# A change to a kernel

A Trainium2 kernel in raw Bass. Each change is traced through the code before it is run; then its result is given, and at the end why.

## The inputs

From the reference program:

~~~python
kernel_name = 'mk_xattn_ffn_d2_seqx_r4_3b4068'
~~~

The reference program's inputs, by name, type and shape:

~~~text
x: float32 [4, 512, 512]
ctx_1024: float32 [4, 512, 256]
fside_BxSx2_0: float32 [4, 512, 2]
L0_xattn_in_proj_w: float32 [512, 256]
L0_xattn_conv_w: float32 [512, 4]
L0_xattn_conv_b: float32 [512]
L0_xattn_x_proj_w: float32 [48, 512]
L0_xattn_dt_proj_w: float32 [512, 16]
L0_xattn_dt_proj_b: float32 [512]
L0_xattn_A_log: float32 [512, 16]
L0_xattn_D: float32 [512]
L0_ffn_weight: float32 [512, 512]
L0_ffn_scale: float32 [512]
L0_ffn_expert_masks: float32 [32, 512, 512]
L0_ffn_router_w: float32 [32, 512]
L1_xattn_Wq: float32 [512, 512]
L1_xattn_Wkv: float32 [256, 1024]
L1_xattn_Wout: float32 [512, 512]
L1_xattn_bout: float32 [512]
L1_ffn_gate_up_packed: int32 [2816, 64]
L1_ffn_gate_up_scales: float16 [4, 2816]
L1_ffn_down_packed: int32 [512, 176]
L1_ffn_down_scales: float16 [11, 512]
~~~

## The kernel

This version passes the check below. Parts that the changes do not touch are left out, as marked.

~~~python
import math
from contextlib import ExitStack
from dataclasses import dataclass
import concourse.bass as bass
from concourse import mybir
F32 = mybir.dt.float32
F16 = mybir.dt.float16
I32 = mybir.dt.int32
U32 = mybir.dt.uint32
ALU = mybir.AluOpType
ACT = mybir.ActivationFunctionType
AX = mybir.AxisListType
P = 128
B, S, D = 4, 512, 512
NT = S // P
TILES = B * NT
DT = D // P
# ... lines 18 to 20 left out
        self.eng, self.sem, self.n = eng, sem, 0
# ... lines 22 to 25 left out
    def wait(self, n=None):
        self.eng.wait_ge(self.sem, self.n if n is None else n)
    def link(self, ins):
        self.mark(ins)
        self.wait()
class Space:
    def __init__(self, nc, ctx, tag):
        self.nc, self.ctx, self.tag, self.sems = nc, ctx, tag, []
    def sb(self, name, shape, dt=F32):
        return self.ctx.enter_context(self.nc.sbuf_tensor(f"{self.tag}_{name}", shape, dt))
    def ps(self, name, shape, dt=F32):
        return self.ctx.enter_context(self.nc.psum_tensor(f"{self.tag}_{name}", shape, dt))
    def sem(self, name):
        s = self.ctx.enter_context(self.nc.semaphore(f"{self.tag}_{name}"))
        self.sems.append(s)
        return s
    def clear(self):
        nc = self.nc
        engines = (nc.sync, nc.tensor, nc.scalar, nc.vector, nc.gpsimd)
# ... lines 45 to 54 left out
def stage_ssm(nc, X, ident, scratch, ins):
    DC, CK = 4, 2
    DR, DS = 16, 16
    PAD = DC - 1
    W = 2
    HALVES = DT // W
    PER = HALVES * DS
# ... lines 62 to 70 stand in the diff
        ctxP = sb("ctxP", [P, B, CK, S + PAD])
        w_tap = sb("w_tap", [P, DC, CK, D])
        w_xp = sb("w_xp", [P, DT, DR + 2 * DS])
        w_dt = sb("w_dt", [DR, D])
        par = sb("par", [P, DT, DC + 3])
        negA = sb("negA", [P, DT, DS])
        skip = sb("skip", [P, DT, P])
        acc = sb("acc", [P, DT, S])
        u = sb("u", [P, 2, DT, S])
        du = sb("du", [P, 2, DT, S])
        delta = sb("delta", [P, 2, DT, S])
# ... lines 82 to 92 left out
        psI = ps("psI", [P, 2, S])
# ... lines 94 to 98 left out
        ctx_in = [sem(f"ctx_in{i}") for i in range(B)]
# ... lines 100 to 104 left out
        abs_done, relu_done, e_done, l_done, delta_done, du_done, z_done = (sem(n) for n in (
# ... lines 106 to 112 left out
        def steps(b, hh):
            return b * HALVES + hh + 1
# ... lines 115 to 131 left out
        with nc.Block() as block:
# ... lines 133 to 151 left out
            def _(pe):
                def convolve(nb, m):
                    e, i = divmod(m, DC * CK)
                    k, c = divmod(i, CK)
                    if i == 0:
# ... lines 157 to 163 stand in the diff
                        mm.then_inc(inproj, 1)
                def project_states(nb):
                    for e in range(DT):
                        pe.wait_ge(u_done, DT * nb + (e + 1 if nb == 0 and e >= 2 else max(e + 1, 2) if nb == 0 else DT))
                        mm = nc.tensor.matmul(psI[0:DR + 2 * DS, 0, :], w_xp[:, e, :], u[:, nb % 2, e, :], start=(e == 0), stop=(e == DT - 1))
                    mm.then_inc(xdbl_ps, 1)
# ... lines 170 to 176 stand in the diff
                        pe.wait_ge(y_done, W * half + w + 1)
                        for t in range(NT):
                            mm = nc.tensor.transpose(psY[:, w, t * P:(t + 1) * P], yo[:, w, t * P:(t + 1) * P], ident[:])
                        mm.then_inc(turned, 1)
                pe.wait_ge(ctx_in[0], 16)
# ... lines 182 to 191 left out
                for g, b, hh, n in passes():
                    j = hh * DS + n
                    half = b * HALVES + hh
                    if n == 0:
                        if half >= 1:
                            turn(half - 1)
                        for w in range(W):
                            if half >= 1:
# ... lines 200 to 217 stand in the diff
                        elif whole(g):
                            pe.wait_ge(hC_both, wholes(g + 1))
# ... lines 220 to 224 left out
            def _(act):
# ... lines 226 to 233 left out
                def gate_z(nb, t):
                    act.wait_ge(ln_done, 1)
                    nc.scalar.activation(zs[:, nb % 2, t, :], X4[:, nb, t, :], ACT.Silu, scale=rstd[:, nb * NT + t, :],
                                         bias=shift[:, nb * NT + t, :]).then_inc(z_done, 1)
                def keep_states(nb):
                    act.wait_ge(xdbl_ps, nb + 1)
                    if nb >= 1:
                        act.wait_ge(bc_out, 16 * nb)
                    nc.scalar.activation(xdbl[:], psI[0:DR + 2 * DS, 0, :], ACT.Copy).then_inc(xdbl_sb, 1)
                def send_states(nb):
                    act.wait_ge(xdbl_sb, nb + 1)
                    act.dma_start(scratch[nb], xdbl[DR:, :]).then_inc(bc_out, 16)
# ... lines 246 to 252 stand in the diff
                    nc.scalar.activation(part, part, ACT.Exp, scale=-1.0).then_inc(e_done, 1)
                    act.wait_ge(e_done, steps(nb, hh))
                    nc.scalar.activation(part, part, ACT.Ln, bias=1.0).then_inc(l_done, 1)
                act.dma_start(w_in, ins["in_proj_wT"].rearrange("(c p) e -> p c e", p=P)).then_inc(w_loaded, 16)
                act.dma_start(par[:], ins["channels"].rearrange("(c p) k -> p c k", p=P)).then_inc(par_in, 16)
# ... lines 258 to 271 left out
                for g, b, hh, n in passes():
# ... lines 273 to 275 left out
                    for w in range(W):
# ... lines 277 to 283 left out
                        nc.scalar.activation(dA[:, q % RA, :], delta[:, b % 2, e, :], ACT.Exp, scale=negA[:, e, n:n + 1]).then_inc(dA_done, 1)
                    if j == 1:
                        for e in range(W, DT):
                            split_step(b, e)
# ... lines 288 to 301 stand in the diff
                            keep_states(b + 1)
                            send_states(b + 1)
# ... lines 304 to 309 left out
            def _(pool):
# ... lines 311 to 320 left out
                def project(g):
                    pool.wait_ge(h_done, W * (g + 1))
                    if g >= RC:
                        pool.wait_ge(summed, W * (g - RC + 1))
                    nc.gpsimd.tensor_tensor(hC[:, 1, g % RC, :], dBu[:, g % RB, 1, :], BC[:, g % RING, 1, :], ALU.mult).then_inc(hC_done[1], 1)
# ... lines 326 to 332 left out
                for g in range(TOTAL):
                    if g + LEAD < TOTAL:
                        weigh_states(*order[g + LEAD])
                    if not whole(g):
                        project(g)
            @block.vector
            def _(dve):
                chain = Tally(dve, own)
# ... lines 341 to 348 stand in the diff
                    part = slice(hh * W, (hh + 1) * W)
                    nc.vector.tensor_tensor(du[:, nb % 2, part, :], delta[:, nb % 2, part, :], u[:, nb % 2, part, :], ALU.mult).then_inc(du_done, 1)
# ... lines 351 to 363 left out
                def project(g, w):
                    dve.wait_ge(h_done, W * g + w + 1)
                    if g >= RC:
                        dve.wait_ge(summed, W * (g - RC) + w + 1)
                    nc.vector.tensor_tensor(hC[:, w, g % RC, :], dA[:, (W * g + w) % RA, :], BC[:, g % RING, 1, :],
                                            ALU.mult).then_inc(hC_both if w else hC_done[0], 1)
                def gate_y(half):
                    b, hh = divmod(half, HALVES)
# ... lines 372 to 377 left out
                def add_results(half):
                    b, hh = divmod(half, HALVES)
# ... lines 380 to 400 left out
                for g, b, hh, n in passes():
# ... lines 402 to 405 left out
                    for w in range(W):
# ... lines 407 to 409 left out
                        nc.vector.tensor_tensor_scan(h, dA[:, q % RA, :], dBu[:, g % RB, w, :], 0.0, ALU.mult, ALU.add).then_inc(h_done, 1)
                    project(g, 0)
                    if whole(g):
                        project(g, 1)
                    if half >= 1 and n == 0:
# ... lines 415 to 427 stand in the diff
                            add_delta(b + 1, 0)
                        if j == 28:
                            weigh_u(b + 1, 0)
                gate_y(B * HALVES - 1)
                add_results(B * HALVES - 1)
# ... lines 433 to 435 left out
def make_identity(nc, tiles, sems):
# ... lines 437 to 445 left out
def stage_experts(nc, X, ident, ident16, gate, scratch, row_sems, shared, ahead, ins):
# ... lines 447 to 449 left out
    NW, SLOTS, XR = 21, 4, 4
    EARLY, SECOND = 6, 10
    SPARE = NW - TILES
    LAST = TILES - NT
    rows, results = scratch
    fetched, returned, mask_in = row_sems
    NS = len(mask_in)
    with ExitStack() as ctx:
        sp_ = Space(nc, ctx, "moe")
        sb, ps, sem = sp_.sb, sp_.ps, sp_.sem
        XP = sb("XP", [P, TILES, D])
        XST = sb("XST", [P, TILES, 2 * DT, P], F16)
        W = sb("W", [P, NW, DT * D], F16)
# ... lines 463 to 465 left out
        ctx0, Wkv, keys_in = ahead
# ... lines 467 to 495 left out
        psO = ps("psO", [P, SLOTS, D])
# ... lines 497 to 499 left out
        psT = psO[:, 0:2]
# ... lines 501 to 520 left out
        before = spare[:, 5632:5632 + TILES * E].rearrange("p (t e) -> p t e", e=E)
        psI = psO[:, 2, 0:TILES]
# ... lines 523 to 525 left out
        loaded, tern_in, consts, mv_done, rooted, xn_done, hi_done, lo_done = (sem(n) for n in (
# ... lines 527 to 529 left out
        cum, ranked, pos_done, tables, parts, evac, zeroed = (sem(n) for n in (
            "cum", "ranked", "pos_done", "tables", "parts", "evac", "zeroed"))
# ... lines 532 to 539 left out
        with nc.Block() as block:
# ... lines 541 to 784 left out
            def _(pe):
# ... lines 786 to 792 left out
                def score(b):
# ... lines 794 to 853 left out
def stage_attention(nc, X, ident, ident16, gate, results, ahead, late, ins):
    H, HD = 32, 16
    CK = 2
    AXES, HALF = 2, HD // 4
    FQ = AXES * HALF
    HW = 4 * HD
    NPAIR = H // 2
    HV = HD + 1
    G, NG = 4, H // 4
    SCALE = HD ** -0.5
    PI = math.pi
    NP_ = 4
# ... lines 866 to 868 left out
    with ExitStack() as ctx:
        a_ = Space(nc, ctx, "att")
        sb = a_.sb
        Wq = sb("Wq", [P, DT, D])
        ctx0, Wkv, keys_in = ahead
        freq = sb("freq", [P, FQ])
        ctxT = (ctx0, sb("ctx1", [P, CK, S]))
# ... lines 876 to 879 left out
        parts16 = sb("parts16", [P, 2, H, HW], F16)
        t_sin = sb("t_sin", [P, D])
        nm = sb("nm", [P, 3, NT, P], F16)
        pick = sb("pick", [P, 2, P], F16)
        stats = sb("stats", [P, TILES, 6])
        Pr = sb("Pr", [P, NP_, 2, S])
# ... lines 886 to 888 left out
        returned_to = (Pr[:, 2:4].rearrange("p i w s -> p (i w) s"), room[:, 0:NT * D].rearrange("p (t d) -> p t d", d=D),
                       room[:, NT * D:2 * NT * D].rearrange("p (t d) -> p t d", d=D),
                       words[:, 0:NT * D].bitcast(F32).rearrange("p (t d) -> p t d", d=D))
        back_in = [ctx.enter_context(nc.semaphore(f"att_back_in{k}")) for k in range(B)]
        wq_in, wout_in = (ctx.enter_context(nc.semaphore(f"att_{k}_in")) for k in ("wq", "wout"))
# ... lines 894 to 900 stand in the diff
        mx = sb("mx", [P, 3, NT, G])
        nmT = sb("nmT", [P, 3, S], F16)
        OT = sb("OT", [P, S])
        rec = sb("rec", [P, NT, G])
        ring = a_.ps("ring", [P, 3, S])
# ... lines 906 to 913 stand in the diff
        table4 = table[:].rearrange("p s w (b t) f -> p s w b t f", t=NT)
        KEYS = 1
# ... lines 916 to 922 stand in the diff
        PIECES = (("turn", 0), ("turn", 1), ("out", 0), ("out", 1), ("turn", 2), ("out", 2), ("out", 3), ("turn", 3),
                  ("out", 4), ("out", 5), ("out", 6), ("out", 7))
        def half(j):
            return slice(HW * (j % 2), HW * (j % 2) + HW)
# ... lines 927 to 933 stand in the diff
                return None
            return PIECES[slot // 4 * 3 + slot % 4]
        def steps():
            for s in range(-LEAD, STEPS + NT):
                yield s, divmod(s, NT), divmod(s + LEAD, NT)
# ... lines 939 to 952 left out
        for b in range(B):
# ... lines 954 to 956 left out
            order.extend(items)
        place = {item: r for r, item in enumerate(order)}
        marks = []
        def batch(b, ob, run):
# ... lines 961 to 968 stand in the diff
            h_turned, xo_done, o_proj, biased, added = (None if first else p_.sem(n) for n in ("h_turned", "xo_done", "o_proj", "biased", "added"))
            readded, rstd_done = (p_.sem(n) if first else None for n in ("readded", "rstd_done"))
            ORDER = KEYS_FIRST if first else MIXED
            dst = (QT, KT)
            if first:
                pos = OT[:, 2 * TILES * FQ:2 * TILES * FQ + TILES * AXES].rearrange("p (t a) -> p t a", a=AXES)
                ang, turns, turns_f = (x.rearrange("p (w t f) -> p w t f", w=2, t=TILES) for x in (
                    t_sin[:, 0:2 * TILES * FQ], t_sin[:, 2 * TILES * FQ:].bitcast(I32), OT[:, 0:2 * TILES * FQ]))
            pos_in, numbered, consts, mv_done, rooted, ang_done, sin_done = (p_.sem(n) if first else None for n in (
# ... lines 978 to 988 stand in the diff
                              v_proj=v_proj, rstd_done=rstd_done, consts=consts))
            def claim(pe, item):
                r = place[(b, *item)]
                if r >= 3:
                    of, kind, n = order[r - 3]
                    if kind == "proj":
                        pe.wait_ge(marks[of]["lo_done"], n + 1)
                    elif kind == "score":
                        pe.wait_ge(marks[of]["maxed"], n + 1)
# ... lines 998 to 1006 left out
            def project(pe, k):
                s, t = ORDER[k]
                rows = slice(t * P, (t + 1) * P)
                out = claim(pe, ("proj", k))
                if k == 0:
                    pe.wait_ge(ctx_in[b], 16)
                if first and k == 0:
                    pe.wait_ge(wkv_in, 16)
                if first and k == ORDER.index((0, 0)):
                    pe.wait_ge(wq_in, 16)
                if s == KEYS:
                    for c in range(CK):
                        mm = nc.tensor.matmul(out, ctxT[b % 2][:, c, rows], Wkv[:, c, 0:D], start=(c == 0), stop=(c == CK - 1))
                else:
                    pe.wait_ge(xT_done, t + 1)
                    for c in range(DT):
                        mm = nc.tensor.matmul(out, xT[:, c, rows], Wq[:, c, :], start=(c == 0), stop=(c == DT - 1))
                mm.then_inc(proj, 1)
            def on_sync(sp):
                def fetch_back(k):
                    sp.dma_start(returned_to[k], resT[:, k * NT:(k + 1) * NT, :]).then_inc(back_in[k], 16)
                if first:
# ... lines 1029 to 1035 left out
                    sp.dma_start(ctxT[1][:], ins["ctxT"][1].rearrange("(c p) s -> p c s", p=P)).then_inc(ctx_in[1], 16)
                if 1 <= b < B - 1:
                    sp.wait_ge(prev["proj"], LAST)
                    sp.wait_ge(prev["v_proj"], NT)
                    sp.dma_start(ctxT[(b + 1) % 2][:], ins["ctxT"][b + 1].rearrange("(c p) s -> p c s", p=P)).then_inc(ctx_in[b + 1], 16)
                if first:
                    sp.wait_ge(readded, TILES)
                else:
                    sp.wait_ge(late.gu_done, b)
                for k in range(PER):
# ... lines 1046 to 1055 stand in the diff
                    if t >= 2:
                        pe.wait_ge(xT_done, t - 1)
# ... lines 1058 to 1073 stand in the diff
                        if n == 0:
                            pe.wait_ge(prev["o_done"], NG)
                        for c in range(DT):
                            mm = nc.tensor.transpose(out[:, c * P:(c + 1) * P], heads[:, n, c * P:(c + 1) * P], ident[:])
                        mm.then_inc(h_turned, 1)
                    else:
                        t, w = divmod(n, 2)
                        if b == 1 and n == 0:
                            pe.wait_ge(wout_in, 32)
# ... lines 1083 to 1086 left out
                        mm.then_inc(o_proj, 1)
                def score(g, kt, n):
# ... lines 1089 to 1100 stand in the diff
                    mm.then_inc(nm_turned, 1)
                def key_scores(g, kt, pair):
                    i = (g * NT + kt) * 2 + pair
                    if kt == 0 and pair == 0:
                        pe.wait_ge(nmT_done, g + 1)
                    if first and i == 0:
# ... lines 1107 to 1113 stand in the diff
                        rows = half(w)
                        nc.tensor.matmul(psT[:, i % 2, w, :], KT[rows, g * G // 2 + pair, kt * P:(kt + 1) * P], QT[rows, g * G // 2 + pair, :], start=True, stop=False)
                    for w in (1 - pair, pair):
                        rows = half(w)
                        mm = nc.tensor.matmul(psT[:, i % 2, w, :], pick[rows, pair, :], nmT[rows, g % 3, :], start=False, stop=True)
# ... lines 1119 to 1128 left out
                def turn_results(g):
                    pe.wait_ge(ot_done, g + 1)
                    out = claim(pe, ("results", g))
                    for qt in range(NT):
                        mm = nc.tensor.transpose(out[:, qt * P:(qt + 1) * P], OT[:, qt * P:(qt + 1) * P], ident[:])
                    mm.then_inc(o_turned, 1)
                def project_first():
                    project(pe, 0)
                    project_values(0)
# ... lines 1138 to 1182 stand in the diff
                        score(m, mk, 0)
                    if here:
                        key_scores(g, kt, 0)
# ... lines 1186 to 1207 left out
            def on_scalar(act):
                def keep_turned(t):
                    act.wait_ge(turned, t + 1)
                    nc.scalar.activation(xT[:, :, t * P:(t + 1) * P], psX[:, t % 2, :].rearrange("p (c k) -> p c k", c=DT),
# ... lines 1212 to 1228 stand in the diff
                def send_maxima(g):
                    act.wait_ge(nm_turned, g + 1)
                    nc.scalar.activation(nmT[:, g % 3, :], bank(("maxima", g))[:, 0:S // 2].bitcast(F16), ACT.Copy).then_inc(nmT_done, 1)
                def keep_results(g):
                    act.wait_ge(av_done, NT * (g + 1))
                    if g >= 1:
                        act.wait_ge(o_turned, g)
                    elif b:
                        act.wait_ge(prev["o_turned"], NG)
                    nc.scalar.activation(OT[:], psO[:], ACT.Copy).then_inc(ot_done, 1)
                def keep_first():
                    act.wait_ge(ang_done, 1)
                    nc.scalar.activation(table[:, 1], ang, ACT.Sin).then_inc(sin_done, 1)
                    act.wait_ge(consts, 2)
                    keep_values(0)
                    high_parts(0)
                    keep_values(1)
# ... lines 1246 to 1284 stand in the diff
                    keep_next()
                for s, (g, kt), (m, mk) in steps():
                    for pair in range(2):
                        i = (g * NT + kt) * 2 + pair
                        if 0 <= g < NG:
                            act.wait_ge(st_done, i + 1)
                            if i >= NP_:
                                act.wait_ge(av_done, (i - NP_) // 2 + 1)
                            nc.scalar.activation(Pr[:, i % NP_], psT[:, i % 2], ACT.Exp).then_inc(exp_done, 1)
# ... lines 1294 to 1305 left out
            def on_vector(dve, chain):
# ... lines 1307 to 1311 left out
                def rotate(k):
# ... lines 1313 to 1317 left out
                    if k >= 1:
                        dve.wait_ge(rot_done, k)
                    elif b:
                        dve.wait_ge(prev["rot_done"], LAST)
                    chain.mark(nc.vector.tensor_tensor(t_sin[:].rearrange("p (h a w) -> p h a w", h=H, w=2), whole, sin, ALU.mult))
                    chain.link(nc.vector.tensor_tensor(whole, whole, cos, ALU.mult))
                    c2, s2 = (x.rearrange("p (a w) -> p a w", w=2) for x in (q, t_sin[:]))
                    chain.link(nc.vector.tensor_tensor(c2[:, :, 0], c2[:, :, 0], s2[:, :, 1], ALU.subtract))
# ... lines 1326 to 1332 stand in the diff
                    dve.wait_ge(biased, t + 1)
                    dve.wait_ge(o_proj, n + 1)
                    nc.vector.tensor_tensor(X4[:, ob, t, cols], X4[:, ob, t, cols], bank(("out", n))[:, 0:WIDE], ALU.add).then_inc(added, 1)
                def normalise(g):
# ... lines 1337 to 1340 left out
                    elif b:
                        dve.wait_ge(prev["o_done"], NG)
                    chain.link(nc.vector.reciprocal(rec[:], o[:, :, :, HD]))
                    if ob is not None and g == 0:
# ... lines 1345 to 1362 stand in the diff
                            chain.mark(nc.vector.bn_stats(stats[:, t, :], X[:, t, :]))
                    if g == NG - 1:
# ... lines 1365 to 1368 left out
                        nc.vector.tensor_scalar(mv[:, NT:, 1:2], mv[:, NT:, 1:2], LN_EPS, None, ALU.add).then_inc(mv_done, 1)
# ... lines 1370 to 1440 left out
                if first:
                    rotate_first()
# ... lines 1443 to 1461 stand in the diff
                        decode(g - NG + 2)
                    if first and kt == NT - 1:
                        row_stats(g)
            def on_gpsimd(pool):
                if first:
                    nc.gpsimd.iota(shift[:, 0:1], [[0, 1]], base=0, channel_multiplier=4).then_inc(numbered, 1)
                    nc.gpsimd.memset(V[:], 0.0).then_inc(consts, 1)
                    pool.wait_ge(consts, 1)
                    nc.gpsimd.memset(V[:, :, 0:H * HV].rearrange("p t (h e) -> p t h e", h=H)[:, :, :, HD:HV], 1.0).then_inc(consts, 1)
# ... lines 1471 to 1473 left out
                    pool.wait_ge(consts, 4)
                    for w in range(2):
                        for pair in range(2):
                            row = w * HW + 32 * pair
                            nc.gpsimd.memset(pick[row:row + 2, pair, :], 1.0).then_inc(consts, 1)
                if b == 1:
                    pool.wait_ge(prev["consts"], 8)
                if b:
                    pool.wait_ge(wout_in, 32)
# ... lines 1483 to 1488 stand in the diff
        with nc.Block() as block:
            @block.sync
# ... lines 1491 to 1524 left out
def late_tiles(nc, ctx):
    GU = 2 * 11 * P
    sb = Space(nc, ctx, "late").sb
    return Late(sb("Vgu", [P, DT, GU], F16), sb("words", [P, GU], I32), sb("sign", [P, GU // 2], I32), sb("shift", [P, 3], I32),
                sb("heads", [P, NT, D]), sb("xo", [P, DT, S]), sb("Wout", [P, DT, D]), sb("bout", [P, D]),
                ctx.enter_context(nc.semaphore("late_vals")), ctx.enter_context(nc.semaphore("late_gu_done")),
                [ctx.enter_context(nc.semaphore(f"late_chunk_in{i}")) for i in range(DT)])
# ... lines 1532 to 1535 left out
def stage_mlp(nc, X, ident, stored, late, ins, out):
# ... lines 1537 to 1544 left out
    with ExitStack() as ctx:
        m_ = Space(nc, ctx, "mlp")
        sb, sem = m_.sb, m_.sem
# ... lines 1548 to 1557 left out
        first = sb("first", [P, 2, S])
# ... lines 1559 to 1574 left out
        consts, own = sem("consts"), sem("own")
        h_turned, xo_done, o_proj, biased, o_added = (sem(n) for n in ("h_turned", "xo_done", "o_proj", "biased", "o_added"))
# ... lines 1577 to 1891 left out
def program(nc, ins, out):
    with ExitStack() as ctx:
        X = ctx.enter_context(nc.sbuf_tensor("X", [P, TILES, D], F32))
        ident = ctx.enter_context(nc.sbuf_tensor("ident", [P, P], F32))
        ident16 = ctx.enter_context(nc.sbuf_tensor("ident16", [P, P], F16))
# ... lines 1897 to 1903 left out
        rows = nc.dram_tensor("rows", (B * S, D), F32).ap()
        results = nc.dram_tensor("results", (B * S, D), F32).ap()
        make_identity(nc, (ident, ident16), id_done)
        stage_ssm(nc, X, ident, bc_rows, ins)
        XS = ctx.enter_context(nc.sbuf_tensor("XS", [P, 4, D], F32))
        tern = ctx.enter_context(nc.sbuf_tensor("tern", [P, DT * D], F16))
        keys_in = [ctx.enter_context(nc.semaphore(f"keys_in{i}")) for i in range(2)]
        Wkv = XS[:].rearrange("p (c h) d -> p c (h d)", c=2)
# ... lines 1912 to 1926 left out
~~~

## The check

Each version is built for the chip and then run in the instruction-level simulator with its race detector on. The run must end, and the outputs must be finite and agree with the reference within bounds. A version can fail by a data race, a semaphore race, a deadlock, NaN or inf, wrong values, a read of memory that it has not written, or a refusal by the build. The simulator fills memory that was never written with NaN and refuses most reads of bytes that still belong to an earlier tile.

## Change 1, to the kernel above

~~~diff
--- before.py
+++ after.py
@@ -62,9 +62,9 @@
     TOTAL = B * PER
     RING, RB, RA, RC = 5, 4, 4, 4
     LEAD = 2
-    FULL, FULL_LAST = 8, 4
+    FULL, FULL_LAST = 4, 4
     LAST = TOTAL - PER
-    STEP = 5
+    BEGIN, STEP = 4, 4
     with ExitStack() as ctx:
         sp_ = Space(nc, ctx, "ssm")
         sb, ps, sem = sp_.sb, sp_.ps, sp_.sem
@@ -157,7 +157,7 @@
                         if e >= 2:
                             pe.wait_ge(u_done, DT * nb + e - 1)
                         elif nb >= 1:
-                            pe.wait_ge(relu_done, DT * nb)
+                            pe.wait_ge(delta_done, HALVES * nb)
                     mm = nc.tensor.matmul(psI[:, e % 2, :], w_tap[:, k, c, e * P:(e + 1) * P], ctxP[:, nb, c, k:k + S],
                                           start=(i == 0), stop=(i == DC * CK - 1))
                     if i == DC * CK - 1:
@@ -170,7 +170,7 @@
                 def project_steps(nb, e):
                     pe.wait_ge(xdbl_sb, nb + 1)
                     if e >= 2:
-                        pe.wait_ge(relu_done, DT * nb + e - 1)
+                        pe.wait_ge(delta_done, steps(nb, 0))
                     nc.tensor.matmul(psI[:, e % 2, :], w_dt[:, e * P:(e + 1) * P], xdbl[0:DR, :], start=True, stop=True).then_inc(dtp, 1)
                 def turn(half):
                     for w in range(W):
@@ -200,18 +200,18 @@
                                 pe.wait_ge(added, W * (half - 1) + w + 1)
                             nc.tensor.matmul(psY[:, w, :], skip[:, hh * W + w, :], u[:, b % 2, hh * W + w, :], start=True, stop=False)
                     if b + 1 < B:
-                        if j == 0:
+                        if j == BEGIN:
                             pe.wait_ge(ctx_in[b + 1], 16)
                             pe.wait_ge(tap_done, DC)
                             pe.wait_ge(padded, 1)
                         for m in range(DT * DC * CK):
-                            if j == m // (DC * CK) * STEP + m % (DC * CK) * STEP // (DC * CK):
+                            if j == BEGIN + m // (DC * CK) * STEP + m % (DC * CK) * STEP // (DC * CK):
                                 convolve(b + 1, m)
                         if j == 21:
                             project_states(b + 1)
-                        if j == 23 or j == 25:
-                            project_steps(b + 1, j - 23)
-                            project_steps(b + 1, j - 22)
+                        if j == 23 or j == 28:
+                            for e in range(0 if j == 23 else W, W if j == 23 else DT):
+                                project_steps(b + 1, e)
                     for w in range(W):
                         if w == 0:
                             pe.wait_ge(hC_done[0], g + 1)
@@ -246,7 +246,8 @@
                 def split_step(nb, e):
                     act.wait_ge(dtp, DT * nb + e + 1)
                     nc.scalar.activation(acc[:, e, :], psI[:, e % 2, :], ACT.Abs, bias=par[:, e, DC + 1:DC + 2]).then_inc(abs_done, 1)
-                    nc.scalar.activation(delta[:, nb % 2, e, :], psI[:, e % 2, :], ACT.Relu, bias=par[:, e, DC + 1:DC + 2]).then_inc(relu_done, 1)
+                    act.wait_ge(abs_done, DT * nb + e + 1)
+                    nc.scalar.activation(psI[:, e % 2, :], psI[:, e % 2, :], ACT.Relu, bias=par[:, e, DC + 1:DC + 2]).then_inc(relu_done, 1)
                 def soften(nb, hh):
                     part = acc[:, hh * W:(hh + 1) * W, :]
                     act.wait_ge(abs_done, DT * nb + (hh + 1) * W)
@@ -288,14 +289,14 @@
                     if b == 0 and j == 3:
                         act.wait_ge(mv_done, 1)
                         nc.scalar.activation(rstd[:], mv[:, :, 1:2], ACT.Sqrt).then_inc(rooted, 1)
-                    if j == 5:
+                    if j == 3:
                         soften(b, 1)
                     if b == 0 and j == 10:
                         for t in range(NT):
                             gate_z(0, t)
                     if b + 1 < B:
-                        if j in (8, 13, 18, 22):
-                            e = (8, 13, 18, 22).index(j)
+                        if j in (11, 15, 19, 22):
+                            e = (11, 15, 19, 22).index(j)
                             gate_u(b + 1, e)
                             gate_z(b + 1, e)
                         if j == 24:
@@ -341,8 +342,8 @@
                 def add_delta(nb, hh):
                     dve.wait_ge(l_done, steps(nb, hh))
                     dve.wait_ge(relu_done, DT * nb + (hh + 1) * W)
-                    part = delta[:, nb % 2, hh * W:(hh + 1) * W, :]
-                    nc.vector.tensor_tensor(part, part, acc[:, hh * W:(hh + 1) * W, :], ALU.add).then_inc(delta_done, 1)
+                    part = slice(hh * W, (hh + 1) * W)
+                    nc.vector.tensor_tensor(delta[:, nb % 2, part, :], psI[:], acc[:, part, :], ALU.add).then_inc(delta_done, 1)
                 def weigh_u(nb, hh):
                     dve.wait_ge(delta_done, steps(nb, hh))
                     dve.wait_ge(u_done, DT * (nb + 1))
@@ -415,13 +416,13 @@
                         gate_y(half - 1)
                     if half >= 1 and n == 1:
                         add_results(half - 1)
-                    if b == 0 and j == 4:
+                    if b == 0 and j == 5:
                         dve.wait_ge(rooted, 1)
                         chain.link(nc.vector.reciprocal(rstd[:], rstd[:]))
                         nc.vector.scalar_tensor_tensor(out=shift[:], in0=mv[:, :, 0:1], scalar=-1.0, in1=rstd[:], op0=ALU.mult, op1=ALU.mult).then_inc(ln_done, 1)
-                    if j == 8:
+                    if j == 4:
                         add_delta(b, 1)
-                    if j == 9:
+                    if j == 6:
                         weigh_u(b, 1)
                     if b + 1 < B:
                         if j == 27:
@@ -894,7 +895,8 @@
         wkv_in = keys_in[1]
         resT = results.rearrange("(t p) d -> p t d", p=P)
         ctx_in = [keys_in[0], *(ctx.enter_context(nc.semaphore(f"att_ctx_in{k}")) for k in range(1, B))]
-        a_.sems.extend([*ctx_in[1:], *back_in, wq_in, wout_in])
+        stacked = [ctx.enter_context(nc.semaphore(f"att_stacked{k}")) for k in range(4)]
+        a_.sems.extend([*ctx_in[1:], *back_in, wq_in, wout_in, *stacked])
         V = sb("V", [P, NT, H * HV + 32 - HV])
         QT = sb("QT", [P, NPAIR, S], F16)
         KT = sb("KT", [P, NPAIR, S], F16)
@@ -906,8 +908,10 @@
         psT = a_.ps("psT", [P, 2, 2, S])
         psO = a_.ps("psO", [P, S])
         psX = psT[:, 0]
-        psV = psT[:, 1, 0, :]
-        psP = [x.bitcast(F16).rearrange("p (h k) -> p h k", h=8) for x in (psT[:, 1, 1, :], psO[:])]
+        psV = psT[:, 1]
+        parts = [x.rearrange("p (h x) -> p h x", h=H) for x in (
+            *(parts16[:, i].rearrange("p h x -> p (h x)") for i in range(2)),
+            *(Pr[:, i].rearrange("p w s -> p (w s)").bitcast(F16) for i in range(2, 4)))]
         X4 = X[:].rearrange("p (b t) d -> p b t d", t=NT)
         mv4 = mv[:].rearrange("p (b t) k -> p b t k", t=NT)
         rstd4 = rstd[:].rearrange("p (b t) k -> p b t k", t=NT)
@@ -916,7 +920,6 @@
         MIXED = ((KEYS, 0), (KEYS, 1), (0, 0), (KEYS, 2), (0, 1), (KEYS, 3), (0, 2), (0, 3))
         KEYS_FIRST = tuple((s, t) for s in (KEYS, 0) for t in range(NT))
         LAST = len(MIXED)
-        FILLS = 2
         STEPS = NT * NG
         LEAD = 6
         WIDE = D // 2
@@ -927,7 +930,7 @@
         def row_order(j):
             return slice(2 * (j % 2) + j // 2, 2 * (j % 2) + j // 2 + 1)
         def slot_of(kt, n):
-            return 2 * (kt // 2) + n % 2, 2 * (kt % 2) + n // 2
+            return 2 * (kt % 2) + n % 2, 2 * (kt // 2) + n // 2
         def piece_at(s, n, ob):
             slot = (s + LEAD) * 2 + n // 2
             if ob is None or n % 2 == 0 or slot % 4 == 3 or slot // 4 * 3 + slot % 4 >= len(PIECES):
@@ -961,8 +964,8 @@
             p_ = Space(nc, ctx, f"att_{run}")
             prev = marks[b - 1] if b else None
             xn_done, turned, xT_done = (p_.sem(n) for n in ("xn_done", "turned", "xT_done"))
-            proj, v_proj, v_done, rot_done, hi_done, lo_done, parts, evac = (
-                p_.sem(n) for n in ("proj", "v_proj", "v_done", "rot_done", "hi_done", "lo_done", "parts", "evac"))
+            proj, v_proj, v_done, rot_done, hi_done, lo_done, twin_done = (
+                p_.sem(n) for n in ("proj", "v_proj", "v_done", "rot_done", "hi_done", "lo_done", "twin_done"))
             scored, maxed, nm_done, nm_turned, nmT_done, st_done, exp_done, av_done, ot_done, o_turned, o_done = (
                 p_.sem(n) for n in ("scored", "maxed", "nm_done", "nm_turned", "nmT_done", "st_done", "exp_done", "av_done", "ot_done", "o_turned", "o_done"))
             first = run == "first"
@@ -978,11 +981,16 @@
                 "pos_in", "numbered", "consts", "mv_done", "rooted", "ang_done", "sin_done"))
             def bank(item):
                 return ring[:, place[(b, *item)] % 3, :]
-            def rows_of(k, low):
-                rows = parts16[:, k % 2].rearrange("p h (r w d) -> p h r w d", r=2, w=2)
-                return rows[:, :, :, low, :] if ORDER[k][0] == KEYS else rows[:, :, low, :, :]
-            def twice(x):
-                return x.rearrange("p (h d) -> p h d", h=H).unsqueeze(2).broadcast_to([P, H, 2, HD])
+            def high_rows(k):
+                rows = parts[k % 4].rearrange("p h (r w d) -> p h r w d", r=2, w=2)
+                return rows[:, :, :, 0, :] if ORDER[k][0] == KEYS else rows[:, :, 0, :, :]
+            def low_rows(k, twin):
+                rows = parts[k % 4].rearrange("p h (r w d) -> p h r w d", r=2, w=2)
+                return rows[:, :, twin, 1, :] if ORDER[k][0] == KEYS else rows[:, :, 1, twin, :]
+            def heads_of(x):
+                return x.rearrange("p (h d) -> p h d", h=H)
+            def await_stacked(eng, k):
+                eng.wait_ge(stacked[k % 4], 16 * (LAST // 4 * b + k // 4 + 1))
             a_.sems.extend(p_.sems)
             marks.append(dict(lo_done=lo_done, maxed=maxed, nmT_done=nmT_done, o_done=o_done, xo_done=xo_done, added=added, av_done=av_done,
                               rot_done=rot_done, nm_done=nm_done, nm_turned=nm_turned, o_turned=o_turned, xn_done=xn_done, proj=proj,
@@ -1046,10 +1054,10 @@
                     sp.dma_start(words[k:P:PER, :], ins["gate_upT"][b * P // PER:(b + 1) * P // PER, :]).then_inc(late.chunk_in[b], 16)
             def on_tensor(pe):
                 def project_values(t):
-                    if t >= 1:
-                        pe.wait_ge(v_done, t)
+                    if t >= 2:
+                        pe.wait_ge(v_done, t - 1)
                     for c in range(CK):
-                        mm = nc.tensor.matmul(psV, ctxT[b % 2][:, c, t * P:(t + 1) * P], Wkv[:, c, D:], start=(c == 0), stop=(c == CK - 1))
+                        mm = nc.tensor.matmul(psV[:, t % 2, :], ctxT[b % 2][:, c, t * P:(t + 1) * P], Wkv[:, c, D:], start=(c == 0), stop=(c == CK - 1))
                     mm.then_inc(v_proj, 1)
                 def turn_rows(t):
                     pe.wait_ge(xn_done, t + 1)
@@ -1058,16 +1066,6 @@
                     for c in range(DT):
                         mm = nc.tensor.transpose(psX[:, t % 2, c * P:(c + 1) * P], xn[:, t, c * P:(c + 1) * P], ident[:])
                     mm.then_inc(turned, 1)
-                def turn_parts(k):
-                    pe.wait_ge(lo_done, k + 1)
-                    for f in range(FILLS):
-                        i = FILLS * k + f
-                        if i >= 2:
-                            pe.wait_ge(evac, i - 1)
-                        for h in range(8):
-                            pair = 8 * f + h
-                            mm = nc.tensor.transpose(psP[f][:, h, :], parts16[:, k % 2, 2 * pair:2 * pair + 2, :], ident16[:])
-                        mm.then_inc(parts, 1)
                 def project_out(kind, n):
                     out = claim(pe, (kind, n))
                     if kind == "turn":
@@ -1089,12 +1087,15 @@
                     i = (g * NT + kt) * NT + n
                     j, qt = slot_of(kt, n)
                     rows, pair = half(j), (g * G + j) // 2
-                    q_step = max(ORDER.index((0, qt)), ORDER.index((KEYS, NT - 1)))
-                    pe.wait_ge(evac, FILLS * q_step + pair // 8 + 1)
+                    if i == 0:
+                        for t in range(NT):
+                            await_stacked(pe, ORDER.index((KEYS, t)))
+                    if g == 0 and kt % 2 == 0 and n % 2 == 0:
+                        await_stacked(pe, ORDER.index((0, qt)))
                     out = claim(pe, ("score", i))
                     nc.tensor.matmul(out, QT[rows, pair, qt * P:(qt + 1) * P], KT[rows, pair, :], start=True, stop=True).then_inc(scored, 1)
                 def turn_maxima(g):
-                    pe.wait_ge(nm_done, g + 1)
+                    pe.wait_ge(nm_done, 2 * (g + 1))
                     v = claim(pe, ("maxima", g))[:, 0:S // 2].bitcast(F16)
                     for qt in range(NT):
                         mm = nc.tensor.transpose(v[:, qt * P:(qt + 1) * P], nm[:, g % 3, qt, :], ident16[:])
@@ -1107,7 +1108,6 @@
                         pe.wait_ge(consts, 8)
                     if i == 1:
                         pe.wait_ge(v_done, NT)
-                        pe.wait_ge(evac, FILLS * LAST)
                     if i >= 2:
                         pe.wait_ge(exp_done, i - 1)
                     for w in (1 - pair, pair):
@@ -1138,45 +1138,36 @@
                     project(pe, 1)
                     project_values(1)
                     project(pe, 2)
-                    turn_parts(0)
                     project(pe, 3)
                     project_values(2)
                     turn_rows(0)
                     turn_rows(1)
-                    turn_parts(1)
                     project(pe, 4)
                     turn_rows(2)
                     turn_rows(3)
-                    turn_parts(2)
                     project(pe, 5)
                     project_values(3)
-                    for k in range(3, LAST - 1):
-                        turn_parts(k)
-                        if k + 3 < LAST:
-                            project(pe, k + 3)
+                    project(pe, 6)
+                    project(pe, 7)
                 def project_next():
                     project_values(0)
+                    project_values(1)
                     turn_rows(0)
                     project(pe, 1)
                     turn_rows(1)
                     project(pe, 2)
                     turn_rows(2)
                     turn_rows(3)
-                    for k in range(LAST - 1):
-                        turn_parts(k)
-                        if k + 3 < LAST:
-                            project(pe, k + 3)
-                        if k == LAST - 3:
-                            project_values(1)
-                            project_values(2)
-                    project_values(3)
+                    for k in range(3, LAST):
+                        project(pe, k)
+                        if k == 4 or k == 6:
+                            project_values(k // 2)
                 if first:
                     project_first()
                 else:
                     project_next()
                 score(0, 0, 0)
                 score(0, 0, 1)
-                turn_parts(LAST - 1)
                 for s, (g, kt), (m, mk) in steps():
                     ahead, here, early = m < NG, 0 <= g < NG, s == -LEAD
                     if ahead and not early:
@@ -1212,17 +1203,20 @@
                                          ACT.Copy).then_inc(xT_done, 1)
                 def keep_values(t):
                     act.wait_ge(v_proj, t + 1)
-                    nc.scalar.activation(V[:, t, 0:H * HV].rearrange("p (h e) -> p h e", h=H)[:, :, 0:HD], psV.rearrange("p (h d) -> p h d", h=H), ACT.Copy).then_inc(v_done, 1)
+                    nc.scalar.activation(V[:, t, 0:H * HV].rearrange("p (h e) -> p h e", h=H)[:, :, 0:HD], psV[:, t % 2, :].rearrange("p (h d) -> p h d", h=H), ACT.Copy).then_inc(v_done, 1)
                 def high_parts(k):
                     act.wait_ge(rot_done, k + 1)
-                    if k >= 2:
-                        act.wait_ge(parts, FILLS * (k - 1))
-                    nc.scalar.activation(rows_of(k, 0), twice(bank(("proj", k))), ACT.Copy).then_inc(hi_done, 1)
-                def keep_parts(k):
+                    if k >= 4:
+                        await_stacked(act, k - 4)
+                    elif k == 2 and first:
+                        act.wait_ge(readded, NT)
+                    elif k == 2:
+                        act.wait_ge(prev["av_done"], NT * NG)
+                    nc.scalar.activation(high_rows(k), heads_of(bank(("proj", k))).unsqueeze(2).broadcast_to([P, H, 2, HD]), ACT.Copy).then_inc(hi_done, 1)
+                def stack_parts(k):
                     s, t = ORDER[k]
-                    for f in range(FILLS):
-                        act.wait_ge(parts, FILLS * k + f + 1)
-                        nc.scalar.activation(dst[s][:, 8 * f:8 * f + 8, t * P:(t + 1) * P], psP[f], ACT.Copy).then_inc(evac, 1)
+                    act.wait_ge(twin_done, k + 1)
+                    act.dma_start_transpose(dst[s][:, :, t * P:(t + 1) * P], parts[k % 4].rearrange("p h x -> p (h x)")).then_inc(stacked[k % 4], 16)
                 def keep_heads(t):
                     act.wait_ge(h_turned, t + 1)
                     nc.scalar.activation(xo[:, :, t * P:(t + 1) * P], bank(("turn", t)).rearrange("p (c k) -> p c k", c=DT), ACT.Copy).then_inc(xo_done, 1)
@@ -1246,39 +1240,37 @@
                     act.wait_ge(mv_done, 1)
                     nc.scalar.activation(rstd[:, 0:NT], mv[:, 0:NT, 1:2], ACT.Sqrt).then_inc(rooted, 1)
                     high_parts(1)
-                    keep_parts(0)
+                    stack_parts(0)
                     keep_values(2)
                     keep_turned(0)
                     keep_turned(1)
                     high_parts(2)
-                    keep_parts(1)
+                    stack_parts(1)
                     high_parts(3)
                     keep_turned(2)
                     keep_turned(3)
-                    keep_parts(2)
+                    stack_parts(2)
                     high_parts(4)
                     keep_values(3)
                     for k in range(3, LAST):
-                        keep_parts(k)
+                        stack_parts(k)
                         if k + 2 < LAST:
                             high_parts(k + 2)
                 def keep_next():
                     keep_values(0)
                     high_parts(0)
+                    keep_values(1)
                     keep_turned(0)
                     keep_turned(1)
                     keep_turned(2)
                     keep_turned(3)
                     high_parts(1)
                     for k in range(LAST):
-                        keep_parts(k)
+                        stack_parts(k)
                         if k + 2 < LAST:
                             high_parts(k + 2)
-                        if k == LAST - 3:
-                            keep_values(1)
-                            keep_values(2)
-                        if k == LAST - 2:
-                            keep_values(3)
+                        if k == 3 or k == 5:
+                            keep_values(k // 2 + 1)
                 if first:
                     keep_first()
                 else:
@@ -1326,7 +1318,8 @@
                     nc.vector.tensor_tensor(c2[:, :, 1], s2[:, :, 0], c2[:, :, 1], ALU.add).then_inc(rot_done, 1)
                 def low_parts(k):
                     dve.wait_ge(hi_done, k + 1)
-                    nc.vector.tensor_tensor(rows_of(k, 1), twice(bank(("proj", k))), rows_of(k, 0), ALU.subtract).then_inc(lo_done, 1)
+                    high = high_rows(k)[:, :, 0, :]
+                    nc.vector.tensor_tensor(low_rows(k, 0), heads_of(bank(("proj", k))), high, ALU.subtract).then_inc(lo_done, 1)
                 def add_projection(n):
                     t, w = divmod(n, 2)
                     cols = slice(w * WIDE, (w + 1) * WIDE)
@@ -1345,18 +1338,6 @@
                         dve.wait_ge(h_turned, NT)
                     nc.vector.tensor_tensor(heads[:].rearrange("p q (h d) -> p q h d", d=HD)[:, :, G * g:G * g + G, :], o[:, :, :, 0:HD],
                                             rec[:].unsqueeze(3).broadcast_to([P, NT, G, HD]), ALU.mult).then_inc(o_done, 1)
-                def keep_maxima(m):
-                    dve.wait_ge(maxed, (m + 1) * G * NT)
-                    if first and m == 0:
-                        dve.wait_ge(consts, 4)
-                    if m >= 3:
-                        dve.wait_ge(nm_turned, m - 2)
-                    elif b and m == 0:
-                        dve.wait_ge(prev["nm_turned"], NG)
-                    nm_hi, nm_lo = (nm[:, m % 3].rearrange("p t (j x) -> p t j x", j=G)[:, :, :, x] for x in range(2))
-                    chain.link(nc.vector.tensor_scalar(nm_hi, mx[:, m % 3], -1.0, None, ALU.mult))
-                    nc.vector.scalar_tensor_tensor(out=nm_lo, in0=mx[:, m % 3], scalar=-1.0, in1=nm_hi,
-                                                   op0=ALU.mult, op1=ALU.subtract).then_inc(nm_done, 1)
                 def row_stats(g):
                     if NG - 2 <= g < NG:
                         for t in range(NT + (g - NG + 2) * 6, NT + (g - NG + 2) * 6 + 6):
@@ -1443,19 +1424,19 @@
                 else:
                     rotate_next()
                 if b:
-                    dve.wait_ge(prev["nm_done"], NG)
+                    dve.wait_ge(prev["nm_done"], 2 * NG)
                 for s, (g, kt), (m, mk) in steps():
                     for n in range(NT):
                         if m < NG:
                             i = (m * NT + mk) * NT + n
                             j, qt = slot_of(mk, n)
+                            if m >= 3 and mk == 0 and n == 0:
+                                dve.wait_ge(nm_done, 2 * (m - 2))
                             dve.wait_ge(scored, i + 1)
-                            nc.vector.tensor_reduce(mx[:, m % 3, qt, row_order(j)], bank(("score", i)), AX.X, ALU.max).then_inc(maxed, 1)
+                            nc.vector.tensor_reduce(mx[:, m % 3, qt, row_order(j)], bank(("score", i)), AX.X, ALU.max, negate=True).then_inc(maxed, 1)
                         piece = piece_at(s, n, ob)
                         if piece and piece[0] == "out":
                             add_projection(piece[1])
-                    if mk == NT - 1 and m < NG:
-                        keep_maxima(m)
                     if kt == 1 and g >= 1:
                         normalise(g - 1)
                     if kt == 2 and NG - 2 <= g < NG:
@@ -1483,6 +1464,29 @@
                     pool.wait_ge(prev["xn_done"], NT)
                 for t in range(NT if ob is not None else 0):
                     nc.gpsimd.tensor_tensor(X4[:, ob, t, :], X4[:, ob, t, :], bout[:], ALU.add).then_inc(biased, 1)
+                if first:
+                    pool.wait_ge(consts, 8)
+                else:
+                    pool.wait_ge(biased, NT)
+                    pool.wait_ge(prev["nm_done"], 2 * NG)
+                for k in range(LAST):
+                    pool.wait_ge(lo_done, k + 1)
+                    if k >= 1:
+                        pool.wait_ge(twin_done, k)
+                    nc.gpsimd.tensor_copy(low_rows(k, 1), low_rows(k, 0)).then_inc(twin_done, 1)
+                pool.wait_ge(twin_done, LAST)
+                for m in range(NG):
+                    nm_hi, nm_lo = (nm[:, m % 3].rearrange("p t (j x) -> p t j x", j=G)[:, :, :, x] for x in range(2))
+                    pool.wait_ge(maxed, (m + 1) * G * NT)
+                    if m >= 3:
+                        pool.wait_ge(nm_turned, m - 2)
+                    elif b and m == 0:
+                        pool.wait_ge(prev["nm_turned"], NG)
+                    if m >= 1:
+                        pool.wait_ge(nm_done, 2 * m)
+                    nc.gpsimd.tensor_copy(nm_hi, mx[:, m % 3]).then_inc(nm_done, 1)
+                    pool.wait_ge(nm_done, 2 * m + 1)
+                    nc.gpsimd.tensor_tensor(nm_lo, mx[:, m % 3], nm_hi, ALU.subtract).then_inc(nm_done, 1)
             return project, (on_sync, on_tensor, on_scalar, on_vector, on_gpsimd)
         own = a_.sem("own")
         projects, programs = zip(*(batch(b, b - 1 if b else None, "first" if b == 0 else f"next{b}") for b in range(B)))
~~~

### Trace

1. The hunks in order.
   - Constants: FULL 8→4, BEGIN=4, STEP=4.
   - `convolve` and `project_steps` wait on `delta_done` instead of `relu_done`. The convolution and step schedule moves.
   - `split_step`: Relu now runs in place in `psI`, after an `abs_done` wait.
   - ACT and DVE pass indices move. `add_delta` reads `psI[:]`.
   - Attention: four `stacked` semaphores; `psV` becomes two banks; `parts` is four buffers (two in `parts16`, two in `Pr[:, 2:4]`).
   - `slot_of` is permuted.
   - The semaphores `parts` and `evac` go and `twin_done` comes.
   - PE transposes and ACT evacuations become `dma_start_transpose`.
   - `low_parts` writes one twin; GpSimd copies the other.
   - `keep_maxima` moves from DVE to GpSimd with `negate=True`; `nm_done` counts two per group.

2. Could `psI` be overwritten before `add_delta` reads it? For nb=1, `split_step` leaves Relu of e=0 in bank 0 and of e=1 in bank 1. `project_steps(1,2)` targets bank 0 and waits `delta_done >= steps(1,0)` = 3, which `add_delta(1,0)` posts. After e=2 and e=3, `convolve(2,0)` waits `delta_done >= HALVES*2` = 4, posted by `add_delta(1,1)`; e=1 takes the same wait. `add_delta` holds `relu_done >= DT*nb+(hh+1)*W`, so both banks are finished on ACT. Closed on both sides. The operand pair is one PSUM and one SBUF tensor, which DVE may take.

3. In-place Relu: Abs reads the bank and Relu overwrites it. `act.wait_ge(abs_done, DT*nb+e+1)` closes that. It is a 4-byte PSUM write, legal for ScalarE.

4. Does `delta`, now written by DVE, collide with ACT's Exp reads two batches back? DVE's scans have consumed those dA results through `dA_done` before, and `l_done` also comes later on ACT. Closed. `acc[0]` for nb+1 is rewritten only after `dtp`, which follows the convolution that waited for the earlier `delta_done`. Closed.

5. Does the new schedule deadlock? PE at j=4 waits for DVE's j=4 `add_delta(b,1)`, which waits `l_done` from ACT's `soften` at j=3, which needs `split_step` at j=1, which needs `dtp` from PE's j=28 of the previous batch. That in turn needs DVE's j=27. DVE at pass 4 needs `summed` only for pass 0 (RC=4), so it arrives.
   - Convolution starts: 4, 8, 12, 16; ends: 7, 11, 15, 19. Gates run at ACT 11, 15, 19, 22.
   - e=2 at PE 12 needs the gate at 11. e=3 at 16 needs the gate at 15.
   - `project_states` at 21 needs the gate at 22. ACT's pass 22 needs dA slots from pass 20 (RA=4, two per pass), and PE has summed 20. No cycle.
   - PE 23 needs ACT's `keep_states` at 24, hence DVE pass 22, hence `summed` of 18. Closed.
   - At b=0, ACT j=3 does the Sqrt before `soften`; DVE's `rooted` wait is now j=5. What sets `mv_done` is left out.

6. FULL=4 sends more second halves to DVE. FULL_LAST=4 already uses that rate in the last batch; TOTAL=128 and LAST=96 both divide by 4. The helper lines are left out.

7. New buffers: `Pr[:, i]` is 1024 fp32 = 2048 fp16 = 32·64, equal to H·HW. Who else owns `Pr[:, 2:4]`? In the first batch it is `returned_to[0]`; `high_parts(2)` waits `readded >= NT`. ACT had already waited `mv_done` for the first NT tiles, so this cannot block on itself; the line counting `readded` is left out. Later batches wait `prev["av_done"] >= NT*NG` = 16. Closed on the printed lines.

8. Does Exp overwrite `Pr[:, 2]` while a transpose still reads it? `score` waits for all four key pieces at i=0. With `slot_of`, kt=0 n=0 gives qt 0, n=2 gives 1, kt=2 n=0 gives 2, n=2 gives 3, each with `await_stacked`. All eight transposes are awaited by kt=2, and `key_scores` trails by LEAD=6 steps, so `st_done` and Exp come after.

9. `stacked` counts: k and k+4 share a semaphore. `high_parts(k+4)` awaits `stacked[k%4] >= 16*(2b+k//4+1)`: k=4, b=0 waits 16. DMA k+4 is issued only afterwards, so 16 can be met only by DMA k. For b=1, k=0 the target is 48, after 32 was awaited by PE, and ACT is behind PE through `st_done`. Last value: 128. No semaphore race.

10. The transposes all issue from ACT, so they form a single stream; the Trainium skill's DMA page warns of corruption only between different transposing streams. 2-byte data, SBUF destination, 128 partitions: legal. The destination `[P, 16, 128]` takes column block `pair` = heads 2·pair and 2·pair+1, which is what the removed `turn_parts` produced. KT and QT of the previous batch: ACT passed the last `av_done`, which follows those matmuls on PE.

11. Who writes all four sub-blocks before the DMA? High, both copies: ACT, `hi_done`. Low twin 0: DVE after `hi_done`. Low twin 1: GpSimd after `lo_done`. The DMA waits `twin_done >= k+1`, which covers all three. Different cores are not an issue, since each partition copies to itself.

12. `psV[:, t%2, :]`: t>=2 waits `v_done >= t-1`, so t=2 waits for t=0. `key_scores` i=1 waits `v_done >= NT`. The removed `evac` wait belonged to a buffer that is gone. The order in `project_next`, values 0, 1, then 2 after project 4 and 3 after project 6, meets ACT's k=3 and k=5. Project 4 needs `lo_done` 2, project 6 needs 4, and ACT reaches both before `keep_values(2)` and `(3)`. No cycle. In `project_first`, project 7 needs `lo_done` 5, reached without project 7.

13. Maxima: `mx` slot for m=3 waits `nm_done >= 2`, both writes of m=0. Next batch waits 8. GpSimd waits `nm_turned >= 1` for m=3 and the previous 4 for m=0. High is read after `nm_done >= 2m+1`. `turn_maxima` waits 2(g+1). The memset ordering holds through `consts` 8. All operands are SBUF, so GpSimd's bar on PSUM is not met. `negate` yields −max if it applies to the result; nm_lo = mx − nm_hi then matches the old formula.

14. Semaphores: four batches lose one net each and four are added, net zero. SBUF does not grow.

15. No fault follows from the printed lines. The riskiest access is Exp over `Pr[:, 2:4]` against the DMA transposes, closed by `await_stacked` in `score`. What remains is the transpose call's own folding and the left-out helpers. The forecast is a pass.

Verdict before the run: it passes the check (chance of passing: 77 in 100).

### Result

The version passed the check. It also gave the right result on a Trainium2 chip.

## Why change 1 passed

A near version failed with a data race:

~~~text
RaceCondition: Single-core race (core 0)
READ(att_QT) without proper synchronization with prior op WRITE(att_QT) that updates att_stacked1 to 32, but this READ only waited on att_stacked1 >= 16. The prior op is SDMA packets on HWDGE queue of Activation (qActDynamicHW) engines 0,1,2,3,4,5,6,7,8,9,10,11,12,13,14,15 (#13 on engine 0).
Prior Instruction I-14599 : ACT DmaTransposeAnt wait:S[att_first_twin_done]>=6 out=[dt.float16@att_QT_set+128:[[8192, 128], [512, 16], [1, 128]]] in=[dt.float16@att_parts16_set+2048:[[4096, 128], [1, 2048]]] tile_src_rows=16 tile_src_cols=128  update:S[att_stacked1]+=16
[cut]
~~~

From that version to this one:

~~~diff
--- before.py
+++ after.py
@@ -931,5 +931,5 @@
             return slice(2 * (j % 2) + j // 2, 2 * (j % 2) + j // 2 + 1)
         def slot_of(kt, n):
-            return 2 * (kt // 2) + n % 2, 2 * (kt % 2) + n // 2
+            return 2 * (kt % 2) + n % 2, 2 * (kt // 2) + n // 2
         def piece_at(s, n, ob):
             slot = (s + LEAD) * 2 + n // 2
@@ -1091,5 +1091,5 @@
                         for t in range(NT):
                             await_stacked(pe, ORDER.index((KEYS, t)))
-                    if g == 0 and kt % 2 == 0 and n < 2:
+                    if g == 0 and kt % 2 == 0 and n % 2 == 0:
                         await_stacked(pe, ORDER.index((0, qt)))
                     out = claim(pe, ("score", i))
~~~

The place most easily broken is PE's read `QT[rows, pair, qt * P:(qt + 1) * P]` in `score`, since the queries now arrive by ACT's `dma_start_transpose`. The code guards it with `if g == 0 and kt % 2 == 0 and n % 2 == 0:` and the changed `slot_of`. At kt=0, n=0 and n=2 give qt 0 and 1; kt=1 reuses those two; kt=2 gives 2 and 3, again at n=0 and n=2; kt=3 reuses them. Every query tile is awaited before its first read, and `i == 0` awaits all four key tiles.

The near version kept the old `slot_of` with `n < 2`. There kt=0 gives qt 0, 0, 1, 1, so only tile 0 was awaited, and kt=1 reached tiles 2 and 3 with no await at all. Its message fits. `twin_done>=6` is k=5, which under `KEYS_FIRST` is query tile 1, written to `att_QT_set+128`. That DMA raises `att_stacked1` to 32, while PE had waited only for 16, the count of key tile 1, k=1. The reading instruction is cut, so the first reader is likely kt=0, n=2.

The deciding rule is the skill's DMA page: only the full completion count says that a DMA's data has landed. The message applies it.

The trace in hindsight. Step 8 decided it: its qt values for kt=0 and kt=2 recount correctly, and all eight transposes are awaited by kt=2. It used them to protect `Pr[:, 2:4]` and did not ask the sharper question, whether each `QT` tile is awaited before `score` reads it, kt=1 included; step 15 likewise named Exp over `Pr` as riskiest. Steps 7 and 13 state false counts: `NG` is `H // 4` = 8, so the `av_done` wait of step 7 is `NT * NG` = 32, not 16, and in step 13 the next batch's `nm_done` wait is `2 * NG` = 16, not 8, and its `nm_turned` wait is 8, not 4. Their conclusions stand, since each printed wait is for the whole previous batch. Steps 4 to 7 rested partly on left-out lines, such as `whole` and the lines counting `readded` and `mv_done`. Step 10 assumed the transpose's folding and step 13 the sign of `negate`; the right result in the simulator and on the chip settles the folding for this kernel.

To carry over. When tiles come by DMA and several tiles share a semaphore by index modulo four, list each tile's first read in loop order and check that the wait just before it names that tile's own count, not an earlier tile's on the same semaphore.
